# A change to a kernel

A Trainium2 kernel in raw Bass. Each change is traced through the code before it is run; then its result is given, and at the end why.

## The kernel

This version passes the check below. Parts that the changes do not touch are left out, as marked.

~~~python
from contextlib import ExitStack, contextmanager
import concourse.bass as bass
from concourse import mybir
F32 = mybir.dt.float32
BF16 = mybir.dt.bfloat16
I32 = mybir.dt.int32
ALU = mybir.AluOpType
ACT = mybir.ActivationFunctionType
AX = mybir.AxisListType
P = 128
BIG = 1.0e30
PART = 2
PARTS = 10
# ... lines 14 to 16 left out
ROW = 68
def program(nc, x_in, src, dst, attr, etype, eweight, W1, b1, W2, b2, U1, c1, U2, c2, gW, gb, bn_g, bn_b,
            ln_g, ln_b, rel, qkv_w, qkv_b, out_w, out_b, out):
    N, D = x_in.shape
    E, A = attr.shape
    NREL = rel.shape[0]
    WN = 125
    NW = N // WN
    EJ = E // WN
    HEADS = 8
    HD = D // HEADS
    PER_TURN = PART * PARTS
    T = -(-((E + NW * (P - 1)) // P) // PER_TURN) * PER_TURN
    TURNS = T // PER_TURN
# ... lines 31 to 37 stand in the diff
    by_window = lambda ap: ap.rearrange("(w p) d -> p w d", p=WN)
    by_lane = lambda ap: ap.rearrange("(l t) c -> l t c", l=P)
    outer = ExitStack()
    def keep(name, shape, dt=F32):
        return outer.enter_context(nc.sbuf_tensor(name, shape, dt))
    @contextmanager
    def stage(title):
# ... lines 45 to 47 left out
            def sb(name, shape, dt=F32):
                return ctx.enter_context(nc.sbuf_tensor(f"{title}_{name}", shape, dt))
# ... lines 50 to 52 left out
    def pipeline(eng, steps):
        furthest = max(ahead for ahead, _ in steps)
        peeled = -(-furthest // PARTS)
        def straight(parts):
            for at in parts:
                for ahead, f in steps:
                    if 0 <= at + ahead < NQ:
                        f((at + ahead) // PARTS, (at + ahead) % PARTS)
        straight(range(-furthest, 0))
        with eng.Fori(0, TURNS - peeled) as g:
            for p in range(PARTS):
                for ahead, f in steps:
                    f(g + (p + ahead) // PARTS, (p + ahead) % PARTS)
        straight(range((TURNS - peeled) * PARTS, NQ))
# ... lines 67 to 84 left out
    with outer:
        PS = outer.enter_context(nc.psum_tensor("PS", [P, 8 * 512], F32))
        def bank(b, parts, cols, at=0):
            return PS[0:parts, b * 512 + at:b * 512 + at + cols]
# ... lines 89 to 91 left out
        H = keep("H", [WN, NW, D])
# ... lines 93 to 102 left out
        iota = keep("iota", [P, P])
        iota1 = keep("iota1", [P, P])
        dmeta = keep("dmeta", [P, T + PER_TURN, 4])
        smeta = keep("smeta", [P, T + PER_TURN, 4])
# ... lines 107 to 126 left out
        with stage("places") as (sb, sem):
            raw = sb("raw", [P, 4, D])
            relraw = sb("relraw", [96, D])
            relpart = sb("relpart", [96, 2, D])
            keys = sb("keys", [WN, 3, EJ], I32)
            wts = sb("wts", [WN, EJ])
            ZT = 8
            zeros = sb("zeros", [P, ZT * ROW])
            lower = sb("lower", [P, P])
            wcol = sb("wcol", [WN, NW])
# ... lines 137 to 143 stand in the diff
            place = sb("place", [WN, 2, EJ], I32)
            small = sb("small", [WN, 10, NW])
            smalli = sb("smalli", [WN, 2, NW], I32)
# ... lines 147 to 160 stand in the diff
            counted, summed = sem("counted"), sem("summed")
            wins, wins_out, wins_in = sem("wins"), sem("wins_out"), sem("wins_in")
            dve_link, placed = sem("dve_link"), sem("placed")
# ... lines 164 to 170 stand in the diff
                    sp.wait_ge(zero_ready, 1)
                    for i, a in enumerate((dst, src, etype)):
                        sp.dma_start(keys[:, i, :], a.rearrange("(p j) -> p j", p=WN)).then_inc(loaded, 16)
                    sp.dma_start(wts[:, :], eweight.rearrange("(p j) -> p j", p=WN)).then_inc(loaded, 16)
# ... lines 175 to 182 stand in the diff
                             (rows1[:, 0, :], b2.unsqueeze(0)), (rows1[:, 1, :], c2.unsqueeze(0)),
                             (rows1[:, 2, :], b1.unsqueeze(0)), (qkvb[:, :], qkv_b.unsqueeze(0)),
                             (c1col[:, :], c1.unsqueeze(1)),
                             (raw[:, 0:3, :], qkv_w.rearrange("(i p) d -> p i d", p=P))]
                    plain += [(relraw[32 * i:32 * i + NREL, :], rel) for i in range(3)]
                    plain += [(vecs[:, i, :], a.partition_broadcast(WN)) for i, a in enumerate((gb, bn_g, bn_b, ln_g, ln_b, out_b))]
                    for o, a in plain:
                        sp.dma_start(o, a).then_inc(weights_in, 16)
                    sp.wait_ge(wins, 2)
                    for i in range(2):
                        sp.dma_start(win_tab[i].rearrange("(p q) -> p q", q=4), wvali[:, i, :]).then_inc(wins_out, 16)
                    sp.wait_ge(wins_out, 32)
                    for i, o in enumerate((off_d, off_s)):
                        sp.dma_start(o[:, :], win_tab[i:i + 1, :]).then_inc(wins_in, 16)
                    sp.wait_ge(wins_in, 32)
                    at = attr.rearrange("(p j) a -> p j a", p=WN)
# ... lines 199 to 213 stand in the diff
                    pool.memset(ones[:, :], 1.0).then_inc(const_made, 1)
                    for t in (iota, iota1):
                        pool.iota(t[:, :], [[1, P]], base=0 if t is iota else 1, channel_multiplier=0,
                                  allow_small_or_imprecise_dtypes=True).then_inc(const_made, 1)
                    pool.iota(wcol[:, :], [[1, NW]], base=0, channel_multiplier=0,
                              allow_small_or_imprecise_dtypes=True).then_inc(const_made, 1)
                    pool.iota(tcol[:, :], [[1, 4]], base=0, channel_multiplier=4,
# ... lines 221 to 232 stand in the diff
                            pool.sem_inc(staged_seen, 1)
# ... lines 234 to 244 stand in the diff
                def _(act):
                    act.wait_ge(turned, 1)
                    act.copy(qkvT[:, :], bank(0, P, 3 * D)).then_inc(turned_out, 1)
                    act.copy(outT[:, :], bank(1, P, D)).then_inc(turned_out, 1)
                    act.wait_ge(placed, 1)
# ... lines 250 to 260 stand in the diff
                @block.tensor
                def _(pe):
                    pe.wait_ge(consts, 2)
                    pe.wait_ge(weights_in, 16 * 24)
                    for i in range(3):
                        nc.tensor.transpose(bank(0, P, D, i * D), raw[:, i, :], ident[:, :])
                    nc.tensor.transpose(bank(1, P, D), raw[:, 3, :], ident[:, :]).then_inc(turned, 1)
                    for k in range(2):
                        pe.wait_ge(counted, k + 1)
# ... lines 270 to 292 stand in the diff
                        for op, bound, sign in ((ALU.is_lt, 0.0, -1.0), (ALU.is_ge, float(WN), 1.0)):
# ... lines 294 to 300 stand in the diff
                        link(v.tensor_tensor_scan(cum[:, :], flat, flat, 0.0, ALU.add, ALU.max))
                        ends, count, tiles, tcum, off = (small[:, i, :] for i in range(5))
                        link(v.tensor_copy(ends, cumw[:, :, EJ - 1]))
                        link(v.tensor_copy(count[:, 0:1], ends[:, 0:1]))
                        v.tensor_tensor(count[:, 1:NW], ends[:, 1:NW], ends[:, 0:NW - 1], ALU.subtract).then_inc(counted, 1)
                        dve.wait_ge(summed, k + 1)
                        total = bank(4 + k, WN, NW)
                        link(v.tensor_scalar(smalli[:, 0, :], total, float(P - 1), None, ALU.add))
                        link(v.tensor_scalar(smalli[:, 1, :], smalli[:, 0, :], 7, None, ALU.arith_shift_right))
                        link(v.tensor_copy(tiles, smalli[:, 1, :]))
                        link(v.tensor_tensor_scan(tcum, tiles, tiles, 0.0, ALU.add, ALU.max))
                        link(v.tensor_tensor(off, tcum, tiles, ALU.subtract))
                        link(v.tensor_scalar(off, off, float(P), -1.0, ALU.mult, ALU.add))
                        link(v.tensor_tensor(off, off, bank(2 + k, WN, NW), ALU.add))
                        link(v.tensor_tensor(off, off, ends, ALU.subtract))
                        link(v.tensor_tensor(off, off, count, ALU.add))
                        link(v.tensor_tensor(cumw, cumw, off.unsqueeze(2).broadcast_to([WN, NW, EJ]), ALU.add))
                        link(v.tensor_tensor(cumw, cumw, onehot[:, :, :], ALU.mult))
                        link(v.tensor_reduce(acc_place, cumw.rearrange("p w j -> p j w"), AX.X, ALU.add))
                        link(v.tensor_copy(ki[:, :], acc_place))
# ... lines 321 to 328 stand in the diff
                        v.tensor_scalar(wvali[:, k, :], wval[:, :], float(NW - 1), float(PITCH), ALU.min,
# ... lines 330 to 335 stand in the diff
                    v.tensor_scalar(ident128[:, :], ident[:, :], float(P), None, ALU.mult)
                    v.tensor_scalar(lane_diag[:, :], ident[:, :], lane[:, 0:1], None, ALU.mult)
# ... lines 338 to 343 stand in the diff
        qm3w = [QM3[:, i, :].rearrange("p (w c) -> p w c", c=PITCH) for i in range(3)]
        scores = keep("scores", [P, T, HEADS])
        def over_windows(col):
            return col.unsqueeze(2).broadcast_to([WN, NW, D])
        def over_nodes(row):
            return row.unsqueeze(1).broadcast_to([WN, NW, D])
        mean, var, std, rstd = (stat[:, i, :] for i in range(4, 8))
        def normalise(dve, link, squared, rooted, n, src_, eps=1e-5):
            v = nc.vector
            link(v.tensor_reduce(mean, src_, AX.X, ALU.add))
            link(v.tensor_scalar(mean, mean, 1.0 / D, None, ALU.mult))
            link(v.tensor_tensor(aux[:, :, :], src_, over_windows(mean), ALU.subtract))
            link(v.tensor_tensor(H[:, :, :], aux[:, :, :], aux[:, :, :], ALU.mult))
            link(v.tensor_reduce(var, H[:, :, :], AX.X, ALU.add))
            v.tensor_scalar(var, var, 1.0 / D, eps, ALU.mult, ALU.add).then_inc(squared, 1)
# ... lines 359 to 368 left out
        def product(title, source, weight, bias, width, prepare, prepare_root, finish, store, at_end=None):
            with stage(title) as (sb, sem):
# ... lines 371 to 374 left out
                picked, turned, turned_out = sem("picked"), sem("turned"), sem("turned_out")
                mixed, finished, stored = sem("mixed"), sem("finished"), sem("stored")
                stride = 256 if width <= 256 else 512
                with nc.Block() as block:
                    @block.vector
                    def _(dve):
                        link = Chain(dve, link_sem)
                        prepare(dve, link, squared, rooted)
                        dve.sem_inc(ready, 1)
                        dve.sem_inc(finished, 1)
# ... lines 385 to 391 left out
                    def _(act):
                        prepare_root(act, squared, rooted)
                        act.wait_ge(ready, 1)
                        with act.Fori(0, NW // BATCH) as g:
                            act.wait_ge(turned, g + 1)
                            act.copy(st[:, :, :], source[:, bass.ds(g * BATCH, BATCH), :]).then_inc(picked, 1)
                            act.wait_ge(turned, g + 2)
                            act.wait_ge(mixed, g + 1)
                            act.copy(hT[:, :, :], banks(0, 256, BATCH, D, WN)).then_inc(turned_out, 1)
                    @block.tensor
                    def _(pe):
                        pe.sem_inc(turned, 1)
                        pe.sem_inc(mixed, 1)
                        with pe.Fori(0, NW // BATCH) as g:
                            pe.wait_ge(picked, g + 1)
                            for i in range(BATCH):
                                last = nc.tensor.transpose(bank(0, D, WN, i * 256), st[:, i, :], ident[0:WN, 0:WN])
# ... lines 409 to 411 left out
                            for i in range(BATCH):
                                o = bank(3, WN, width, i * stride)
                                last = nc.tensor.matmul(o, hT[:, i, :], weight, start=True, stop=bias is None)
                                if bias is not None:
                                    last = nc.tensor.matmul(o, ones[0:1, 0:WN], bias, start=False, stop=True)
# ... lines 417 to 426 left out
        def edge_pass(kind, table, meta, off, name):
            with stage(name) as (sb, sem):
# ... lines 429 to 432 left out
                S = sb("S", [P, PARTS, PART, WN])
# ... lines 434 to 438 left out
                s_ready, turned, turned_out, mixed, used = (sem("s_ready"), sem("turned"), sem("turned_out"),
# ... lines 440 to 444 left out
                    rows = sb("rows", [P, PARTS, PART, ROW])
# ... lines 446 to 459 left out
                WIDTH = {"mlp": D + 2, "gcn": D, "rel": D + 1, "attend": D + HEADS}.get(kind)
# ... lines 461 to 472 left out
                with nc.Block() as block:
                    @block.gpsimd
                    def _(pool):
                        def gather(g, p):
                            pool.wait_ge(idx_ready, part(g, p) + 1)
                            pool.sem_inc(idx_seen, 1)
                            for k in range(PART):
                                pool.indirect_dma_start(
                                    out=gbuf[:, p, k, :], out_offset=None, in_=table,
                                    in_offset=bass.IndirectOffsetOnAxis(ap=slot[:, p, k:k + 1], axis=0)
# ... lines 483 to 485 left out
                    def _(sp):
                        if kind == "mlp":
                            def fetch(g, p):
                                sp.wait_ge(turned, part(g, p) + 1)
                                sp.wait_ge(meta_ready, part(g, p) + 1)
                                sp.dma_start(rows[:, p, :, :], by_src[:, tile(g, p), :]).then_inc(rows_in[p], 16)
                            pipeline(sp, [(0, fetch)])
                    @block.scalar
                    def _(act):
                        if kind != "gcn":
                            act.sem_inc(turned_out, 2)
                        act.sem_inc(made, MSGS)
                        if kind == "mlp":
                            act.sem_inc(meta_ready, PARTS)
                        if kind != "mlp":
                            act.wait_ge(index_made, 1)
                        def pick(g, p):
                            act.wait_ge(rows_free, part(g, p) + 1)
                            if kind == "mlp":
                                act.wait_ge(rows_in[p], g * 16 + 16)
                                act.copy(slot[:, p, :], rows[:, p, :, A]).then_inc(idx_ready, 1)
                            else:
                                act.copy(slot[:, p, :], index[:, tile(g, p)]).then_inc(idx_ready, 1)
                        def pick_meta(g, p):
# ... lines 510 to 513 left out
                            act.copy(mslot[:, p, :, :], m).then_inc(meta_ready, 1)
                        def evacuate(g, p):
# ... lines 516 to 519 left out
                            act.copy(lt[0:parts, p % 2, :, :], turned_at(p, parts) if kind == "mlp" else turned_b(p, parts)).then_inc(turned_out, 1)
                        def relu(g, p):
# ... lines 522 to 525 left out
                            act.copy(hm[:, p % MSGS, :, D], mslot[:, p, :, 2]).then_inc(made, 1)
                        def exponent(g, p):
# ... lines 528 to 530 left out
                            nc.scalar.activation(hm[:, p % MSGS, :, D:D + HEADS], dsc[:, p % MSGS, :, :], ACT.Exp,
                                                 scale=float(HD) ** -0.5).then_inc(made, 1)
                        def save_sorted(g, p):
                            act.wait_ge(mixed, part(g, p) + 3)
                            act.copy(tmeta[:, tile(g, p), :], mixed_at(p, P, 2)).then_inc(used, 1)
                        if kind == "mlp":
                            pipeline(act, [(8, pick), (6, pick_meta), (4, evacuate), (2, relu)])
                        elif kind == "gcn":
                            act.sem_inc(used, PARTS)
                            pipeline(act, [(8, pick), (6, pick_meta), (2, save_sorted)])
# ... lines 541 to 547 stand in the diff
                        if kind == "mlp":
                            pe.sem_inc(turned, PARTS)
                        if kind != "score":
                            pe.sem_inc(released, PARTS)
                        if kind == "rel":
                            pe.wait_ge(cleared, 1)
                        def turn(g, p):
                            q = part(g, p)
                            pe.wait_ge(turned_out, q + 1)
                            if kind == "mlp":
                                pe.wait_ge(rows_in[p], g * 16 + 16)
                                pe.sem_inc(pe_seen, 1)
                            else:
                                pe.wait_ge(s_ready, q + 1)
                            for k in range(PART):
                                if kind == "mlp":
                                    last = nc.tensor.transpose(turned_at(p, A)[:, k, :], rows[:, p, k, 0:A], ident[:, :])
                                elif kind == "rel":
                                    last = nc.tensor.transpose(turned_b(p, 96)[:, k, :], toh[:, p, k, :], ident_b[:, :])
                                else:
                                    last = nc.tensor.transpose(turned_b(p, WN)[:, k, :], Sb[:, p, k, :], ident_b[:, :])
                            last.then_inc(turned, 1)
                        def spread_keys(g, p):
                            pe.wait_ge(turned_out, part(g, p) + 1)
                            pe.wait_ge(meta_ready, part(g, p) + 1)
                            for k in range(PART):
                                o = turned_at(p, P)[:, k, :]
                                nc.tensor.matmul(o, lanes[:, p, k:k + 1].broadcast_to([P, P]), ident128[:, :], start=True, stop=False)
                                last = nc.tensor.matmul(o, ones_b[:, :], lane_diag[:, :], start=False, stop=True)
                            last.then_inc(turned, 1)
                        regs = [pe.alloc_register(f"{name}_pe_window{i}") for i in range(MSGS * PART)]
                        def mix(g, p):
# ... lines 580 to 583 left out
                            pe.wait_ge(turned_out, q + 3)
                            pe.wait_ge(used, q + PARTS - 1)
                            for k in range(PART):
                                lhs = lt[:, p % 2, k, :]
                                if kind == "mlp":
                                    last = nc.tensor.matmul(mixed_at(p, P, D)[:, k, :], lhs[0:A, :], W1b[:, :], start=True, stop=True)
                                elif kind == "rel":
                                    last = nc.tensor.matmul(mixed_at(p, P, D)[:, k, :], lhs[0:96, :], relS[:, :], start=True, stop=True)
                                elif kind == "gcn":
                                    last = nc.tensor.matmul(mixed_at(p, P, 2)[:, k, :], lhs, mslot[:, p, k, 0:2], start=True, stop=True)
                                else:
                                    cols, skip = (D, 0) if kind == "score" else (HEADS, D)
                                    for i in range(3):
                                        last = nc.tensor.matmul(mixed_at(p, P, cols)[:, k, :], lhs[0:WN, :],
                                                                QM3[:, i, bass.ds(at[k] + skip, cols)], start=(i == 0), stop=(i == 2))
                            last.then_inc(mixed, 1)
                        def total(g, p):
# ... lines 601 to 607 left out
                            elif kind == "rel":
                                pe.wait_ge(used, q + PARTS + 1)
                            else:
                                pe.wait_ge(msg_ready, q + PARTS + 1)
                            for k in range(PART):
                                rhs = gbuf[:, p, k, :] if kind == "gcn" else hm[:, p % MSGS, k, 0:WIDTH]
                                last = nc.tensor.matmul(summed_at(p, WIDTH)[:, k, :], S[:, p, k, :], rhs, start=True, stop=True)
# ... lines 615 to 621 stand in the diff
                        if kind != "mlp":
                            v.tensor_copy(index[:, :], meta[:, :, 0]).then_inc(index_made, 1)
                        v.memset(hm[:, :, :, :], 1.0).then_inc(cleared, 1)
                        v.memset(acc[:, :, :], 0.0).then_inc(cleared, 1)
                        dve.wait_ge(cleared, 2)
                        dve.sem_inc(added, 4)
                        if kind != "gcn":
                            dve.sem_inc(used, PARTS)
                        if kind == "gcn":
                            dve.sem_inc(turned_out, 2)
                        if kind == "score":
                            dve.sem_inc(released, PARTS)
                        if kind == "attend":
                            dve.sem_inc(msg_ready, PARTS)
                        def one_hot(g, p):
# ... lines 637 to 641 left out
                            if kind == "gcn":
                                for k in range(PART):
                                    last = v.tensor_scalar(S[:, p, k, :], iota1[:, 0:WN], mslot[:, p, k, 1:2],
                                                           mslot[:, p, k, 2:3], ALU.is_equal, ALU.mult)
                            else:
                                last = v.tensor_tensor((Sb if kind == "score" else S)[:, p, :, :], iota1[:, 0:WN].unsqueeze(1).broadcast_to([P, PART, WN]),
                                                       dl(p).unsqueeze(2).broadcast_to([P, PART, WN]), ALU.is_equal)
                            if kind == "attend":
                                last = v.tensor_tensor(Sb[:, p, :, :], iota1[:, 0:WN].unsqueeze(1).broadcast_to([P, PART, WN]),
                                                       dl(p).unsqueeze(2).broadcast_to([P, PART, WN]), ALU.is_equal)
                            if kind == "rel":
                                last = v.tensor_tensor(toh[:, p, :, :].rearrange("e k (c r) -> e k c r", c=3),
                                                       iota[:, 0:32].unsqueeze(1).unsqueeze(1).broadcast_to([P, PART, 3, 32]),
                                                       mslot[:, p, :, 1:2].unsqueeze(2).broadcast_to([P, PART, 3, 32]), ALU.is_equal)
                            last.then_inc(s_ready, 1)
                        def sort_tile(g, p):
                            q = part(g, p)
                            dve.wait_ge(turned, q + 1)
                            for k in range(PART):
                                last = v.tensor_scalar(below[:, p, k, :], turned_at(p, P)[:, k, :], mslot[:, p, k, 3:4], 0.0,
                                                       ALU.is_lt, ALU.add, accum_out=rank[:, p % 2, k:k + 1])
                            last.then_inc(rank_written, 1)
                            dve.wait_ge(rank_written, q + 1)
                            dve.wait_ge(mixed, q + 1)
                            v.tensor_tensor(lt[:, p % 2, :, :], iota[:, :].unsqueeze(1).broadcast_to([P, PART, P]),
                                            rank[:, p % 2, :].unsqueeze(2).broadcast_to([P, PART, P]),
                                            ALU.is_equal).then_inc(turned_out, 1)
# ... lines 669 to 674 left out
                        def times_relation(g, p):
# ... lines 676 to 679 left out
                            v.tensor_tensor(hm[:, p % MSGS, :, 0:D], mixed_at(p, P, D), gbuf[:, p, :, :], ALU.mult).then_inc(used, 1)
                        def score(g, p):
# ... lines 682 to 684 left out
                            v.tensor_tensor(tmp[:, p % MSGS, :, :], mixed_at(p, P, D), gbuf[:, p, :, :], ALU.mult).then_inc(used, 1)
                            dve.wait_ge(used, q + PARTS + 1)
                            dve.sem_inc(product_done, 1)
# ... lines 688 to 690 left out
                        def shift(g, p):
# ... lines 692 to 694 left out
                            v.tensor_tensor(dsc[:, p % MSGS, :, :], scores[:, tile(g, p), :], mixed_at(p, P, HEADS),
                                            ALU.subtract).then_inc(used, 1)
                        def weigh(g, p):
# ... lines 698 to 700 left out
                            for k in range(PART):
                                last = v.tensor_tensor(
                                    hm[:, p % MSGS, k, 0:D].rearrange("e (h d) -> e h d", h=HEADS),
                                    gbuf[:, p, k, :].rearrange("e (h d) -> e h d", h=HEADS),
                                    hm[:, p % MSGS, k, D:D + HEADS].unsqueeze(2).broadcast_to([P, HEADS, HD]), ALU.mult)
                            last.then_inc(msg_ready, 1)
                        regs = [dve.alloc_register(f"{name}_dve_window{i}") for i in range(MSGS * PART)]
                        at = []
                        def add_up(g, p):
                            q = part(g, p)
                            if p % MSGS == 0:
                                dve.load(regs, off[0:1, bass.ds(g * PER_TURN + p * PART, MSGS * PART)])
                                at[:] = [dve.snap(r, min_val=0, max_val=(NW - 1) * PITCH) for r in regs]
                            dve.wait_ge(released, q + PARTS + 1)
                            for k in range(PART):
                                dve.wait_ge(added, q * 2 + (k + 3))
                                a = acc[:, k, bass.ds(at[p % MSGS * PART + k], WIDTH)]
                                v.tensor_tensor(a, summed_at(p, WIDTH)[:, k, :], a, ALU.add).then_inc(added, 1)
                        pipeline(dve, {"mlp": [(5, one_hot), (2, add_gathered), (0, add_up)],
# ... lines 720 to 726 stand in the diff
            G = MAXG
            R = G * HEADS
            assert ROUNDS * SLOTS * G == T
            with stage("max") as (sb, sem):
                dsel = sb("dsel", [P, SLOTS, 2, G, HEADS])
                dlT = sb("dlT", [R, SLOTS, P])
                first = sb("first", [R, SLOTS, P + 1])
                reset = sb("reset", [R, SLOTS, P])
                best = sb("best", [R, SLOTS, P])
                mrhs = sb("mrhs", [P, SLOTS, G, HEADS + 1])
                S8 = sb("S8", [P, SLOTS, G, WN])
                gap = sb("gap", [WN, SLOTS, G])
                cand = sb("cand", [WN, SLOTS, G, HEADS])
# ... lines 740 to 742 left out
                                                             sem("link"))
# ... lines 744 to 760 left out
                with nc.Block() as block:
                    @block.scalar
                    def _(act):
                        def pick(g, p):
# ... lines 765 to 767 left out
                            act.copy(dsel[:, p, 1, :, :], tmeta[:, t, 1].unsqueeze(2).broadcast_to([P, G, HEADS])).then_inc(picked, 1)
                        def lanes(g, p):
                            act.wait_ge(turned, turn_of(g, p) + 1)
                            act.copy(dlT[:, p, :], turned_at(p, P)).then_inc(dl_out, 1)
                        def unturn(g, p):
                            act.wait_ge(back, turn_of(g, p) + 1)
                            act.copy(mrhs[:, p, :, 0:HEADS], bank(3, P, R).rearrange("e (t h) -> e t h", t=G)).then_inc(back_out, 1)
                        act.wait_ge(cleared, 4)
                        act.sem_inc(back_out, 1)
                        rounds(act, [(3, pick), (2, lanes), (1, unturn)])
                    @block.tensor
                    def _(pe):
                        def turn(g, p):
                            pe.wait_ge(scanned, turn_of(g, p) + 1)
                            pe.sem_inc(pe_seen, 1)
                            pe.wait_ge(picked, turn_of(g, p) + 1)
                            pe.sem_inc(pe_seen, 1)
# ... lines 785 to 793 left out
                        def spread_out(g, p):
# ... lines 795 to 797 left out
                            for i in range(G):
                                last = nc.tensor.matmul(spread_at(p)[:, i * (HEADS + 1):(i + 1) * (HEADS + 1)], S8[:, p, i, :],
# ... lines 800 to 935 left out
            link_sem, squared, rooted, summed = sem("link"), sem("squared"), sem("rooted"), sem("summed")
# ... lines 937 to 993 left out
                link_sem, squared, rooted, stored, done = sem("link"), sem("squared"), sem("rooted"), sem("stored"), sem("done")
# ... lines 995 to 1080 left out
~~~

## The check

Each version is built for the chip and then run in the instruction-level simulator with its race detector on. The run must end, and the outputs must be finite and agree with the reference within bounds. A version can fail by a data race, a semaphore race, a deadlock, NaN or inf, wrong values, a read of memory that it has not written, or a refusal by the build. The simulator fills memory that was never written with NaN and refuses most reads of bytes that still belong to an earlier tile.

## Change 1, to the kernel above

~~~diff
--- before.py
+++ after.py
@@ -31,7 +31,6 @@
     NQ = T // PART
     assert N == NW * WN and E == EJ * WN and D == 128 and A == 64 and NW % 5 == 0
     dst_rows = nc.dram_tensor("dst_rows", (P * T, ROW), F32, kind="Internal").ap()
-    src_rows = nc.dram_tensor("src_rows", (P * T, 4), F32, kind="Internal").ap()
     win_tab = nc.dram_tensor("win_tab", (2, T), I32, kind="Internal").ap()
     tables = [nc.dram_tensor(f"table{i}", (N, D), F32, kind="Internal").ap() for i in range(7)]
     tab_p, tab_h, tab_x0, tab_x1, tab_x2, tab_k, tab_v = tables
@@ -137,7 +136,8 @@
             TQ = T // 4
             tcol = sb("tcol", [TQ, 4])
             onehot = sb("onehot", [WN, NW, EJ], BF16)
-            cum = sb("cum", [WN, NW * EJ])
+            cum_all = sb("cum", [P, NW * EJ])
+            cum = cum_all[0:WN, :]
             cumw = cum[:, :].rearrange("p (w j) -> p w j", j=EJ)
             kf = H[:, :, :].rearrange("p w d -> p (w d)")[:, 0:5 * EJ].rearrange("p (i j) -> p i j", i=5)
             ki = sb("ki", [WN, EJ], I32)
@@ -147,14 +147,22 @@
             wcmp = sb("wcmp", [TQ, 4, NW])
             wval = sb("wval", [TQ, 4])
             wvali = sb("wvali", [TQ, 2, 4], I32)
-            meta = sb("meta", [WN, EJ, 8])
+            meta = sb("meta", [WN, EJ, 9])
             RING = 17
             HALF = [(0, 9), (9, 8)]
             CHUNKS = EJ // RING
             assert CHUNKS * RING == EJ and TQ <= P
             rowbuf = sb("rowbuf", [WN, RING, ROW])
-            smallbuf = sb("smallbuf", [WN, RING, 4])
-            placebuf = sb("placebuf", [WN, 2, RING], I32)
+            smallbuf = sb("smallbuf", [WN, RING, 5])
+            placebuf = sb("placebuf", [WN, RING], I32)
+            tiles_b = sb("tiles_b", [WN, T], BF16)
+            zeros_b = sb("zeros_b", [WN, T], BF16)
+            SLOTS = HALF[0][1]
+            LAG = HALF[1][1]
+            CODE = T + 3 * P
+            assert T <= 512 and SLOTS * CODE <= NW * EJ and NREL <= 32 and N <= 4096
+            spots = onehot[:, :, :].rearrange("p w j -> p (w j)")[:, 0:SLOTS * CODE].rearrange("p (s c) -> p s c", c=CODE)
+            CODE_BANK = (6, 7, 0)
             loaded, zero_ready, zeroed = sem("loaded"), sem("zero_ready"), sem("zeroed")
             const_made, consts = sem("const_made"), sem("consts")
             weights_in, turned, turned_out = sem("weights_in"), sem("turned"), sem("turned_out")
@@ -164,7 +172,7 @@
             attr_in = [sem(f"attr_in{h}") for h in range(2)]
             scattered = [sem(f"scattered{h}") for h in range(2)]
             staged, staged_seen = sem("staged"), sem("staged_seen")
-            smeta_in = sem("smeta_in")
+            spotted, spots_used, decoded_in = sem("spotted"), sem("spots_used"), sem("decoded_in")
             with nc.Block() as block:
                 @block.sync
                 def _(sp):
@@ -175,8 +183,6 @@
                     sp.wait_ge(zero_ready, 1)
                     z = zeros[:, :].unsqueeze(1).broadcast_to([P, T // ZT, ZT * ROW])
                     sp.dma_start(dst_rows.rearrange("(l g t) c -> l g (t c)", l=P, t=ZT), z).then_inc(zeroed, 16)
-                    z = zeros[:, 0:ZT * 4].unsqueeze(1).broadcast_to([P, T // ZT, ZT * 4])
-                    sp.dma_start(src_rows.rearrange("(l g t) c -> l g (t c)", l=P, t=ZT), z).then_inc(zeroed, 16)
                     plain = [(X[:, :, :], by_window(x_in)), (W1a[:, :], W1[0:D, :]), (W1b[:, :], W1[D:D + A, :]),
                              (W2s[:, :], W2), (U1a[:, :], U1[0:D, :]), (U1b[:, :], U1[D:2 * D, :]), (U2s[:, :], U2),
                              (gWs[:, :], gW), (raw[:, 3, :], out_w),
@@ -199,15 +205,13 @@
                     def load(c):
                         for h, (lo, n) in enumerate(HALF):
                             if not isinstance(c, int):
-                                sp.wait_ge(scattered[h], c * (32 * n))
+                                sp.wait_ge(scattered[h], c * (16 * n))
                             sp.dma_start(rowbuf[:, lo:lo + n, 0:A], at[:, bass.ds(c * RING + lo, n), :]).then_inc(attr_in[h], 16)
                     load(0)
                     with sp.Fori(1, CHUNKS) as c:
                         load(c)
                     for h, (lo, n) in enumerate(HALF):
-                        sp.wait_ge(scattered[h], 32 * n * CHUNKS)
-                    sp.dma_start(smeta[:, 0:T, :], by_lane(src_rows)).then_inc(smeta_in, 16)
-                    sp.wait_ge(smeta_in, 16)
+                        sp.wait_ge(scattered[h], 16 * n * CHUNKS)
                     sp.wait_ge(weights_in, 16 * len(plain))
                 @block.gpsimd
                 def _(pool):
@@ -221,12 +225,14 @@
                               allow_small_or_imprecise_dtypes=True).then_inc(const_made, 1)
                     pool.iota(lane[:, :], [[0, 1]], base=0, channel_multiplier=1,
                               allow_small_or_imprecise_dtypes=True).then_inc(const_made, 1)
-                    pool.wait_ge(const_made, 6)
+                    pool.iota(tiles_b[:, :], [[1, T]], base=-(T // 2), channel_multiplier=0,
+                              allow_small_or_imprecise_dtypes=True).then_inc(const_made, 1)
+                    pool.wait_ge(const_made, 7)
                     pool.affine_select(out=ident[:, :], in_=ones[:, :], compare_op=ALU.is_equal, fill=0.0, base=0,
                                        pattern=[[-1, P]], channel_multiplier=1).then_inc(consts, 1)
                     pool.affine_select(out=lower[:, :], in_=ones[:, :], compare_op=ALU.is_gt, fill=0.0, base=0,
                                        pattern=[[1, P]], channel_multiplier=-1).then_inc(consts, 1)
-                    pool.wait_ge(zeroed, 32)
+                    pool.wait_ge(zeroed, 16)
                     def send(c):
                         for h, (lo, n) in enumerate(HALF):
                             pool.wait_ge(staged, c * 2 + (h + 1))
@@ -234,11 +240,10 @@
                             pool.wait_ge(attr_in[h], c * 16 + 16)
                             pool.sem_inc(staged_seen, 1)
                             for j in range(lo, lo + n):
-                                for i, (rows, buf) in enumerate(((dst_rows, rowbuf), (src_rows, smallbuf))):
-                                    pool.indirect_dma_start(
-                                        out=rows, in_=buf[:, j, :], in_offset=None,
-                                        out_offset=bass.IndirectOffsetOnAxis(ap=placebuf[:, i, j:j + 1], axis=0)
-                                    ).then_inc(scattered[h], 16)
+                                pool.indirect_dma_start(
+                                    out=dst_rows, in_=rowbuf[:, j, :], in_offset=None,
+                                    out_offset=bass.IndirectOffsetOnAxis(ap=placebuf[:, j:j + 1], axis=0)
+                                ).then_inc(scattered[h], 16)
                     with pool.Fori(0, CHUNKS) as c:
                         send(c)
                 @block.scalar
@@ -250,11 +255,12 @@
                     def put(c):
                         for h, (lo, n) in enumerate(HALF):
                             if not isinstance(c, int):
-                                act.wait_ge(scattered[h], c * (32 * n))
+                                act.wait_ge(scattered[h], c * (16 * n))
+                                act.wait_ge(spotted, c * RING + (lo + n - RING))
                             j = bass.ds(c * RING + lo, n)
                             act.copy(rowbuf[:, lo:lo + n, A:ROW], meta[:, j, 0:4])
-                            act.copy(smallbuf[:, lo:lo + n, :], meta[:, j, 4:8])
-                            act.copy(placebuf[:, :, lo:lo + n], place[:, :, j]).then_inc(staged, 1)
+                            act.copy(smallbuf[:, lo:lo + n, :], meta[:, j, 4:9])
+                            act.copy(placebuf[:, lo:lo + n], place[:, 0, j]).then_inc(staged, 1)
                     put(0)
                     with act.Fori(1, CHUNKS) as c:
                         put(c)
@@ -270,23 +276,40 @@
                         nc.tensor.matmul(bank(2 + k, WN, NW), lower[0:WN, 0:WN], small[:, 1, :], start=True, stop=True)
                         nc.tensor.matmul(bank(4 + k, P, NW), ones[0:WN, :], small[:, 1, :], start=True,
                                          stop=True).then_inc(summed, 1)
+                    pe.wait_ge(turned_out, 2)
+                    pe.wait_ge(placed, 1)
+                    for i in range(3):
+                        nc.tensor.matmul(bank(CODE_BANK[i], P, T), zeros_b[:, 0:P], zeros_b[:, :], start=True, stop=False)
+                    with pe.Fori(0, CHUNKS) as c:
+                        for s in range(RING):
+                            pe.wait_ge(spotted, c * RING + (s + 1))
+                            spot = spots[:, s % SLOTS, :]
+                            for i in range(3):
+                                last = nc.tensor.matmul(bank(CODE_BANK[i], P, T), spot[:, T + i * P:T + (i + 1) * P],
+                                                        spot[:, 0:T], start=False, stop=False)
+                            last.then_inc(spots_used, 1)
+                    for i in range(3):
+                        last = nc.tensor.matmul(bank(CODE_BANK[i], P, T), zeros_b[:, 0:P], zeros_b[:, :], start=False, stop=True)
+                    last.then_inc(decoded_in, 1)
                 @block.vector
                 def _(dve):
                     link = Chain(dve, dve_link)
                     v = nc.vector
                     v.memset(relraw[:, :], 0.0)
+                    v.memset(zeros_b[:, :], 0.0)
                     v.memset(zeros[:, :], 0.0).then_inc(zero_ready, 1)
                     link(v.memset(meta[:, :, :], 0.0))
                     for m in (dmeta, smeta, tmeta):
                         link(v.memset(m[:, T:T + PER_TURN, :], 0.0))
-                    dve.wait_ge(const_made, 6)
+                    link(v.memset(smeta[:, 0:T, 3], 0.0))
+                    dve.wait_ge(const_made, 7)
                     dve.wait_ge(loaded, 64)
                     link(v.tensor_copy(meta[:, :, 2], wts[:, :]))
-                    link(v.tensor_copy(meta[:, :, 5], keys[:, 2, :]))
                     kv, hi, lo, fix, acc_place = (kf[:, i, :] for i in range(5))
                     for k in range(2):
                         link(v.tensor_copy(kv, keys[:, k, :]))
-                        link(v.tensor_copy(meta[:, :, 4 if k == 0 else 0], kv))
+                        if k == 1:
+                            link(v.tensor_copy(meta[:, :, 0], kv))
                         link(v.tensor_scalar(ki[:, :], kv, 1.0 / WN, None, ALU.mult))
                         link(v.tensor_copy(hi, ki[:, :]))
                         link(v.scalar_tensor_tensor(out=lo, in0=hi, scalar=-float(WN), in1=kv, op0=ALU.mult, op1=ALU.add))
@@ -294,7 +317,18 @@
                             link(v.tensor_scalar(fix, lo, bound, sign, op, ALU.mult))
                             link(v.tensor_tensor(hi, hi, fix, ALU.add))
                             link(v.scalar_tensor_tensor(out=lo, in0=fix, scalar=-float(WN), in1=lo, op0=ALU.mult, op1=ALU.add))
-                        link(v.tensor_scalar(meta[:, :, 1 if k == 0 else 6], lo, 1.0, None, ALU.add))
+                        if k == 0:
+                            link(v.tensor_scalar(meta[:, :, 1], lo, 1.0, None, ALU.add))
+                        else:
+                            link(v.tensor_scalar(fix, lo, 1.0, 32.0, ALU.add, ALU.mult))
+                            link(v.tensor_copy(lo, keys[:, 2, :]))
+                            link(v.tensor_tensor(fix, fix, lo, ALU.add))
+                            link(v.tensor_copy(lo, keys[:, 0, :]))
+                            link(v.scalar_tensor_tensor(out=fix, in0=fix, scalar=4096.0, in1=lo, op0=ALU.mult, op1=ALU.add))
+                            link(v.tensor_copy(place[:, 1, :], fix))
+                            for i, (shift, mask) in enumerate(((16, 255), (8, 255), (0, 255))):
+                                link(v.tensor_scalar(ki[:, :], place[:, 1, :], shift, mask, ALU.arith_shift_right, ALU.bitwise_and))
+                                link(v.tensor_copy(meta[:, :, 6 + i], ki[:, :]))
                         link(v.tensor_tensor(onehot[:, :, :], hi.unsqueeze(1).broadcast_to([WN, NW, EJ]),
                                              wcol[:, :].unsqueeze(2).broadcast_to([WN, NW, EJ]), ALU.is_equal))
                         flat = onehot[:, :, :].rearrange("p w j -> p (w j)")
@@ -321,8 +355,12 @@
                         link(v.tensor_scalar(place[:, k, :], ki[:, :], 7, None, ALU.arith_shift_right))
                         link(v.tensor_copy(fix, place[:, k, :]))
                         link(v.scalar_tensor_tensor(out=lo, in0=fix, scalar=-float(P), in1=acc_place, op0=ALU.mult, op1=ALU.add))
-                        link(v.scalar_tensor_tensor(out=place[:, k, :], in0=lo, scalar=float(T), in1=fix, op0=ALU.mult,
-                                                    op1=ALU.add))
+                        if k == 0:
+                            link(v.scalar_tensor_tensor(out=place[:, 0, :], in0=lo, scalar=float(T), in1=fix, op0=ALU.mult,
+                                                        op1=ALU.add))
+                        else:
+                            link(v.tensor_copy(meta[:, :, 5], lo))
+                            link(v.tensor_scalar(meta[:, :, 4], fix, float(T // 2), None, ALU.subtract))
                         link(v.tensor_tensor(wcmp[:, :, :], tcum[0:TQ, :].unsqueeze(1).broadcast_to([TQ, 4, NW]),
                                              tcol[:, :].unsqueeze(2).broadcast_to([TQ, 4, NW]), ALU.is_le))
                         link(v.tensor_reduce(wval[:, :], wcmp[:, :, :], AX.X, ALU.add))
@@ -330,6 +368,18 @@
                                         ALU.mult).then_inc(wins, 1)
                     dve.wait_ge(wins, 2)
                     dve.sem_inc(placed, 1)
+                    dve.sem_inc(spots_used, LAG)
+                    with dve.Fori(0, CHUNKS) as c:
+                        for h, (lo_, n) in enumerate(HALF):
+                            dve.wait_ge(staged, c * 2 + (h + 1))
+                            for s in range(lo_, lo_ + n):
+                                dve.wait_ge(spots_used, c * RING + (s + 1))
+                                spot = spots[:, s % SLOTS, :]
+                                v.tensor_scalar(spot[:, 0:T], tiles_b[:, :], smallbuf[:, s, 0:1], None, ALU.is_equal)
+                                for i in range(3):
+                                    last = v.tensor_scalar(spot[:, T + i * P:T + (i + 1) * P], iota[0:WN, :], smallbuf[:, s, 1:2],
+                                                           smallbuf[:, s, 2 + i:3 + i], ALU.is_equal, ALU.mult)
+                                last.then_inc(spotted, 1)
                     dve.wait_ge(consts, 2)
                     v.tensor_copy(ones_b[:, :], ones[:, :])
                     v.tensor_copy(ident_b[:, :], ident[:, :])
@@ -338,6 +388,17 @@
                     dve.wait_ge(weights_in, 16 * 24)
                     hi_, rest = relpart[:, 0, :], relpart[:, 1, :]
                     split_parts(link, relraw[:, :], relS, hi_, rest)
+                    code, codei = cum_all[:, 0:T], cum_all[:, T:2 * T].bitcast(I32)
+                    parti = cum_all[:, 2 * T:3 * T].bitcast(I32)
+                    dve.wait_ge(decoded_in, 1)
+                    link(v.tensor_copy(code, bank(CODE_BANK[2], P, T)))
+                    for i, unit in ((1, 256.0), (0, 65536.0)):
+                        link(v.scalar_tensor_tensor(out=code, in0=bank(CODE_BANK[i], P, T), scalar=unit, in1=code,
+                                                    op0=ALU.mult, op1=ALU.add))
+                    link(v.tensor_copy(codei, code))
+                    for i, shift, mask in ((0, 0, 4095), (1, 12, 31), (2, 17, 127)):
+                        link(v.tensor_scalar(parti, codei, shift, mask, ALU.arith_shift_right, ALU.bitwise_and))
+                        link(v.tensor_copy(smeta[:, 0:T, i], parti))
         QM = keep("QM", [WN, NW * PITCH])
         qmw = QM[:, :].rearrange("p (w c) -> p w c", c=PITCH)
         QM3 = keep("QM3", [WN, 3, NW * PITCH], BF16)
@@ -541,7 +602,7 @@
                         elif kind in ("rel", "score"):
                             pipeline(act, [(8, pick), (6, pick_meta), (4, evacuate)])
                         else:
-                            pipeline(act, [(8, pick), (6, pick_meta), (5, evacuate), (3, exponent)])
+                            pipeline(act, [(8, pick), (8, pick_meta), (5, evacuate), (3, exponent)])
                     @block.tensor
                     def _(pe):
                         pe.sem_inc(mixed, 2)
@@ -615,7 +676,7 @@
                             last.then_inc(released, 1)
                         pipeline(pe, {"mlp": [(4, turn), (3, mix), (1, total)], "rel": [(4, turn), (3, mix), (1, total)],
                                       "gcn": [(4, spread_keys), (2, mix), (1, total)], "score": [(4, turn), (3, mix)],
-                                      "attend": [(5, turn), (4, mix), (1, total)]}[kind])
+                                      "attend": [(6, turn), (4, mix), (1, total)]}[kind])
                     @block.vector
                     def _(dve):
                         v = nc.vector
@@ -720,7 +781,7 @@
                                        "gcn": [(5, one_hot), (3, sort_tile), (0, add_up)],
                                        "rel": [(5, one_hot), (2, times_relation), (0, add_up)],
                                        "score": [(5, one_hot), (2, score)],
-                                       "attend": [(5, one_hot), (4, shift), (2, weigh), (0, add_up)]}[kind])
+                                       "attend": [(7, one_hot), (3, shift), (2, weigh), (0, add_up)]}[kind])
         def greatest_scores():
             SLOTS = 5
             ROUNDS = T // MAXG // SLOTS
~~~

### Trace

1. Hunks in order.
 (a) `src_rows` in DRAM is gone.
 (b) `cum_all` is [P, NW*EJ], with `cum` its first 125 partitions.
 (c) `meta` has 9 columns, `smallbuf` 5, `placebuf` one plane; `tiles_b`, `zeros_b`, the view `spots` over `onehot`, and PSUM banks 6, 7, 0 are new.
 (d) Semaphores `spotted`, `spots_used`, `decoded_in` replace `smeta_in`.
 (e) SP: one zero DMA fewer, `scattered` counts halved, `smeta` load removed.
 (f) Pool: a seventh constant, `zeroed` 16, one scatter per column.
 (g) ACT: extra wait on `spotted`, new copy shapes.
 (h) PE: zeroing, accumulating and closing matmuls.
 (i) DVE: memsets, code packing, byte split, `Fori` of one-hots, decode.
 (j) attend: `pick_meta` 6 to 8, `turn` 5 to 6, `one_hot` 5 to 7, `shift` 4 to 3.

2. Counts. `const_made`: ones, iota, iota1, wcol, tcol, lane and tiles_b make 7; both waits say 7. `zeroed`: one DMA gives 16, and the wait is 16. `scattered[0]`: 9 scatters of 16 per chunk is 144 = 16*9; `scattered[1]` is 128 = 16*8. SP, ACT and the final SP wait use these numbers. All close.

3. Do the fields keep their meaning? The old `smeta` row was (dst, type, src local + 1, 0). The new code is ((lo+1)*32 + type)*4096 + dst. With lo ≤ 124 and type ≤ 31 the maximum is 4031*4096 + 4095 = 16,515,071, below 2^24, so fp32 holds it exactly. Decode takes `(0, 0, 4095), (1, 12, 31), (2, 17, 127)`: dst, type, local + 1. Column 3 is set by `v.memset(smeta[:, 0:T, 3], 0.0)`. An empty place sums to 0 and gives an all-zero row, as the zeroed DRAM did.

4. Is overwriting `lo` harmful? `fix` takes lo+1 first, then `lo` is a temporary. `onehot` uses only `hi`, and `lo` and `fix` are recomputed from `acc_place`. `place[:, 1, :]` is scratch until its shifted value replaces it; `place[:, 0, :]` is untouched for k = 1. Every step is linked. Closed.

5. Bytes. Shifts 16, 8, 0 with mask 255 go to meta 6, 7, 8, then smallbuf 2, 3, 4, used as `smallbuf[:, s, 2 + i:3 + i]`, landing in banks 6, 7, 0. Decode copies bank 0, adds 256*bank 7 and 65536*bank 6. A byte up to 255 is exact in bf16. `tiles_b` runs from -T/2 to T/2-1, at most 256 in magnitude under `T <= 512`, also exact. meta 4 is `fix - T//2`, the same shift. lhsT selects the lane and rhs the tile, so output is [lane, tile], the layout of `by_lane` at row lane*T + tile. Each place has one edge, so sums are exact.

6. PSUM. Bank 0 held the qkv transposes; ACT copies it and raises `turned_out` to 2, and PE has `pe.wait_ge(turned_out, 2)` before the zeroing matmul. The window sums use banks 2 to 5. A [P, T] fp32 output of at most 512 columns is one bank. Each bank has its own group: `start=True` over all 128 partitions and T columns, later matmuls `start=False`. The Trainium skill's PSUM page says first_mm clears only its own bank, so interleaved groups do not clear each other. DVE reads only after `decoded_in`, carried by the last matmul; the skill's TensorE page says matmuls complete in program order. Each decoding instruction has at most one PSUM tensor input.

7. Who writes `zeros_b`? The DVE memset comes early; PE waits for `placed`, which follows DVE's wait for `wins` 2, raised by a later DVE instruction's completion. The strict FIFO of VectorE puts the memset before that. `tiles_b` is covered by `const_made` 7.

8. Do ring slots in `spots` get overwritten early? Let q = c*17 + s. Slots go 0..8 for s = 0..8, then 0..7 for s = 9..16, then 0 again. s = 9 reuses s = 0, distance 9; next chunk's s = 0 (q = 17) reuses s = 9 of chunk 0, distance 8. DVE waits `spots_used` ≥ q+1 with 8 primed: PE has completed q-7 spots, that is 0..q-8. For q = 17 this is 0..9, covering q = 9 exactly. For q = 9 it is 0..1, covering 0. For next chunk's s = 8 the distance is 17. A middle chunk c = 5, s = 0 (q = 85) needs q = 77 done, and waits 86 - 8 = 78 spots. The last chunk is the same. Closed with no slack.

9. Is the priming a semaphore race? DVE issues `dve.sem_inc(spots_used, LAG)` before any one-hot; PE's first increment needs `spotted` ≥ 1, raised by a later DVE instruction. The two incrementers are ordered, and a wait above 8 can be met only by PE's counted increments.

10. `smallbuf` reuse. ACT waits `spotted` ≥ c*17 + (lo+n-17): for c = 1, half 0 that is 9, half 1 it is 17, exactly the columns DVE has consumed. DVE waits `staged` ≥ 2c+h+1. A cycle? ACT chunk c needs pool and DVE of chunk c-1; DVE chunk c needs ACT chunk c and PE eight spots back; PE needs DVE only. No edge returns forward. PE's earlier waits (`counted`, `turned_out`, `placed`) are met before DVE's loop.

11. Coverage and reuse. Each slot is written in full, T + 3*128 columns. `onehot` was last read by a linked DVE multiply. `cum_all[:, 0:3T]` is idle by the decode and each region is written before it is read, rows 125 to 127 included. The asserts on `SLOTS * CODE` and the space total depend on sizes that are not printed; growth is roughly 4*EJ plus 4*T bytes with small parts, so no sum can be formed.

12. attend, iteration i. ACT: pick(i+8), pick_meta(i+8), evacuate(i+5), exponent(i+3). PE: turn(i+6), mix(i+4), total(i+1). DVE: one_hot(i+7), shift(i+3), weigh(i+2), add_up(i). For q: pick_meta at q-8, one_hot q-7, turn q-6, evacuate q-5, mix q-4, shift q-3, exponent q-3, weigh q-2, total q-1, add_up q. Only shift and exponent share an index, and exponent follows shift with no return edge at that index.

13. Back edges there. turn(q) at q-6 needs `turned_out` q+1 with 2 primed, so evacuate(q-2), at q-7. mix(q) at q-4 needs `used` q+9 with 10 primed, so shift(q-2), at q-5. one_hot(q) reuses slots of q-10, whose total is at q-11, before q-7. `mslot` for pick_meta(q) was read by one_hot(q-10), at q-17. Its guard is in omitted lines, as are those of one_hot and shift; printed thresholds use part numbers, not leads. `furthest` is 7 or 8, so `peeled` stays 1. The regs in mix and add_up keep their leads. No cycle.

14. Legality. Shift then bitwise_and on int32 with immediates matches the raw-bit mode. Scatters have one [125, 1] offset column. `zeros_b` and `spots` are bf16 on both matmul operands. The pool touches no PSUM.

15. Weighing. No fault was found. The riskiest access is DVE rewriting slot 0 at the start of each chunk while PE may still read it, closed by `dve.wait_ge(spots_used, c * RING + (s + 1))` with `LAG` 8. Remaining doubt lies in unprinted sizes and guards. The forecast is a pass.

Verdict before the run: it passes the check (chance of passing: 82 in 100).

### Result

The version passed the check.

## Why change 1 passed

A near version read memory that it had not written, or went out of bounds:

~~~text
RuntimeError: Attempt to read data for sbuf tensor smeta (id: 20) accessed memory that's partially uninitialized
~~~

From that version to this one:

~~~diff
--- before.py
+++ after.py
@@ -302,4 +302,5 @@
                     for m in (dmeta, smeta, tmeta):
                         link(v.memset(m[:, T:T + PER_TURN, :], 0.0))
+                    link(v.memset(smeta[:, 0:T, 3], 0.0))
                     dve.wait_ge(const_made, 7)
                     dve.wait_ge(loaded, 64)
~~~

The removed load, `sp.dma_start(smeta[:, 0:T, :], by_lane(src_rows))`, wrote all four columns of `smeta`. The new decode loop writes `smeta[:, 0:T, i]` for i = 0, 1, 2 only, and the older memset covers only `m[:, T:T + PER_TURN, :]`. Column 3 of the first T tiles therefore has one writer, `link(v.memset(smeta[:, 0:T, 3], 0.0))`.

The near version differs by that line alone, and the message names `smeta` as "partially uninitialized". The reader is likely the ACT copy in `pick_meta` that fills `mslot`, whose source is in left-out lines. The message names no instruction. The deciding rule, that unwritten bytes may as a rule not be read, comes from the message and the stated check.

Columns 0 to 2 also hold. The largest code, 4031*4096 + 4095 = 16,515,071, stays below 2^24, and every byte is at most 255. The one-hot ring reuses a slot after at least 8 spots, which `dve.wait_ge(spots_used, c * RING + (s + 1))` covers with `LAG` 8. A larger `LAG`, or a skewed ring without that wait, is not run. The simulator pass does not prove the same on a chip.

The trace in hindsight. The forecast was right. Step 3 decided it: it lists the three decoded columns and quotes the memset that writes column 3. The last step ranks the ring slot as riskiest, while the near run failed on column 3.
Step 12 is false in "Only shift and exponent share an index": `(8, pick), (8, pick_meta)` puts those two on one index as well, on ACT in order.
Step 13 is false in "`furthest` is 7 or 8": the PE list for attend has 6 as its largest lead; `peeled` is 1 there too.
The result settles, for this checker, step 11's asserts and space and step 13's unprinted guards of `pick_meta`, `one_hot` and `shift`. Step 7 rested on VectorE's FIFO order for the memset's completion.

To carry over. When a whole-row DMA load of a buffer is replaced by per-column engine writes, list every column and range the load covered and find a writer for each, including a column that only ever carried zeros.
